# A change to a kernel

A Trainium2 kernel in Tile. Each change is traced through the code before it is run; then its result is given, and at the end why.

## The inputs

From the reference program:

~~~python
kernel_name = 'mk_perceiver_d4_seqx_r4_16a352'
~~~

The reference program's inputs, by name, type and shape:

~~~text
x: float32 [2, 64, 256]
ctx_768: float32 [2, 1024, 192]
mask_BxS2_bk0: bool [2, 1024]
L0_xattn_ln_x_g: float32 [192]
L0_xattn_ln_x_b: float32 [192]
L0_xattn_ln_l_g: float32 [256]
L0_xattn_ln_l_b: float32 [256]
L0_xattn_qn_g: float32 [64]
L0_xattn_kn_g: float32 [64]
L0_xattn_Wq: float32 [256, 256]
L0_xattn_Wkv: float32 [512, 192]
L0_xattn_Wlkv: float32 [512, 256]
L0_xattn_Wo: float32 [256, 256]
L0_xattn_bo: float32 [256]
L0_attn_Wq: float32 [256, 512]
L0_attn_Wkv: float32 [256, 128]
L0_attn_Wo: float32 [512, 256]
L0_attn_norm_w: float32 [256]
L0_attn_norm_b: float32 [256]
L0_attn_out_norm_w: float32 [256]
L0_attn_out_norm_b: float32 [256]
L0_ffn_router_w: float32 [8, 256]
L0_ffn_w1: float32 [8, 256, 512]
L0_ffn_w2: float32 [8, 512, 256]
L1_xattn_Wq: float32 [256, 256]
L1_xattn_bq: float32 [256]
L1_xattn_Wk: float32 [192, 256]
L1_xattn_bk: float32 [256]
L1_xattn_Wv: float32 [192, 256]
L1_xattn_bv: float32 [256]
L1_xattn_Wo: float32 [256, 256]
L1_xattn_bo: float32 [256]
L1_attn_W: float32 [32, 256]
L1_attn_b: float32 [32]
L1_ffn_gate_w: float32 [256, 8]
L1_ffn_w1: float32 [8, 256, 1024]
L1_ffn_b1: float32 [8, 1024]
L1_ffn_w2: float32 [8, 1024, 256]
L1_ffn_b2: float32 [8, 256]
L2_xattn_w_q: float32 [256, 1024]
L2_xattn_w_k: float32 [192, 1024]
L2_xattn_w_v: float32 [192, 1024]
L2_xattn_w_o: float32 [1024, 256]
L2_xattn_b_o: float32 [256]
L2_attn_qkv_w: float32 [256, 768]
L2_attn_qkv_b: float32 [768]
L2_attn_qn_scale: float32 [16]
L2_attn_qn_bias: float32 [16]
L2_attn_kn_scale: float32 [16]
L2_attn_kn_bias: float32 [16]
L2_attn_ttt_gate: float32 [256, 1024]
L2_attn_ttt_val: float32 [256, 1024]
L2_attn_ttt_proj: float32 [1024, 256]
L2_attn_proj_w: float32 [256, 256]
L2_attn_proj_b: float32 [256]
L2_ffn_router_w: float32 [8, 256]
L2_ffn_w_gate: float32 [8, 512, 256]
L2_ffn_w_up: float32 [8, 512, 256]
L2_ffn_w_down: float32 [8, 256, 512]
L3_xattn_Wq: float32 [256, 256]
L3_xattn_bq: float32 [256]
L3_xattn_Wk: float32 [192, 256]
L3_xattn_bk: float32 [256]
L3_xattn_Wv: float32 [192, 256]
L3_xattn_bv: float32 [256]
L3_xattn_W1: float32 [256, 512]
L3_xattn_b1: float32 [512]
L3_xattn_W2: float32 [512, 256]
L3_xattn_b2: float32 [256]
L3_attn_Wz: float32 [256, 256]
L3_attn_bz: float32 [256]
L3_attn_Wh: float32 [256, 256]
L3_attn_bh: float32 [256]
L3_ffn_Wg: float32 [256, 8]
L3_ffn_bg: float32 [8]
L3_ffn_W0: float32 [8, 256, 1024]
L3_ffn_b0: float32 [8, 1024]
L3_ffn_W1: float32 [8, 256, 1024]
L3_ffn_b1: float32 [8, 1024]
L3_ffn_W2: float32 [8, 1024, 256]
L3_ffn_b2: float32 [8, 256]
~~~

## The kernel

This version passes the check below. Parts that the changes do not touch are left out, as marked.

~~~python
from contextlib import ExitStack, contextmanager
import concourse.bass as bass
import concourse.tile as tile
from concourse import mybir
from concourse.masks import make_identity
from concourse._compat import with_exitstack
F32 = mybir.dt.float32
U8 = mybir.dt.uint8
BF16 = mybir.dt.bfloat16
U32 = mybir.dt.uint32
AF = mybir.ActivationFunctionType
ALU = mybir.AluOpType
AX = mybir.AxisListType
PSUM = bass.MemoryType.PSUM
ET = mybir.EngineType
P = 128
D = 256
NB = 2
# ... lines 19 to 37 left out
    at, places = 0, {}
# ... lines 39 to 43 left out
COL, N_COL = _places(_COL)
SMALL, N_SMALL = _places(_SMALL)
@with_exitstack
def tile_perceiver(ctx: ExitStack, tc: tile.TileContext, i: dict, out: bass.AP):
    nc = tc.nc
    const = ctx.enter_context(tc.tile_pool(name="const", bufs=1))
    xpool = ctx.enter_context(tc.tile_pool(name="x", bufs=2))
    tok = ctx.enter_context(tc.tile_pool(name="tok", bufs=2))
    small = ctx.enter_context(tc.tile_pool(name="small", bufs=4))
    wpool = ctx.enter_context(tc.tile_pool(name="w", bufs=1))
    def stage_pool(**given):
        return tc.tile_pool(reuse_waits="tile", **given)
# ... lines 56 to 67 left out
    def bank():
        return psum_now["b"].tile([P, 512], F32, tag="b", name="bank")
    def two_banks():
        return psum_now["a"].tile([P, 1024], F32, tag="a", name="two_banks")
    def stat(n=1, name="stat"):
        return small.tile([P, n], F32, tag=f"s{n}", bufs=12 if n == 1 else 4, name=name)
    turn = [0]
    def evacuate(dst, src, on_vector=False):
# ... lines 76 to 92 left out
    W_BUFS = {"w8": 6, "w4": 4, "w2": 6}
    def weight(name, index=None):
        src = i[name] if index is None else i[name][index]
# ... lines 96 to 108 left out
    ctxA = const.tile([P, NB, 2, 512], F32, name="ctxA")
    ctxB = const.tile([P, NB, 512], F32, name="ctxB")
    l1f_b2 = const.tile([8, D], F32, name="l1f_b2")
    l3f_b2 = const.tile([8, D], F32, name="l3f_b2")
    nc.scalar.dma_start(cols, i["cols"])
    nc.scalar.dma_start(ctx_gb, i["ctx_gb"])
    def row(name):
        at, n = ROW[name]
        return rows[:, at : at + n]
    def col(name, k=0):
        at, _ = COL[name]
        return cols[:, at + k : at + k + 1]
    def router(name, c):
        at, n = SMALL[name]
        return routers[:, c, at : at + n]
    ident = const.tile([P, P], F32, name="ident")
# ... lines 125 to 129 left out
    ones = const.tile([P, P], F32, name="ones")
# ... lines 131 to 135 left out
        channel_multiplier=1,
# ... lines 137 to 139 left out
        channel_multiplier=-1,
# ... lines 141 to 149 left out
    place = const.tile([P, 1], F32, name="place")
    nc.gpsimd.iota(
        place, pattern=[[0, 1]], base=0, channel_multiplier=1,
        allow_small_or_imprecise_dtypes=True,
# ... lines 154 to 157 left out
        bit = bits[:, k : k + 1]
# ... lines 159 to 168 left out
    iota8 = const.tile([P, 8], F32, name="iota8")
    nc.gpsimd.iota(
        iota8, pattern=[[1, 8]], base=0, channel_multiplier=0,
        allow_small_or_imprecise_dtypes=True,
# ... lines 173 to 175 left out
        nc.scalar.activation(junk, behind, func, scale=0.0)
    def rstd_of(var, n=1, then=None, bias=eps, scale=1.0):
        root, r = stat(n, "root"), stat(n, "rstd")
        nc.scalar.activation(root, var, AF.Sqrt, bias=bias, scale=scale)
        if then is not None:
            table_for(then, root[:, 0:1])
        nc.vector.reciprocal(r, root)
        return r
    def layernorm(src, name="xl", tag="xl", twice=False, then=None):
        st = stat(6, "bn_st")
        nc.vector.bn_stats(st, src)
        mv = stat(2, "bn_mv")
# ... lines 188 to 196 left out
        return transposed(xl, 2, on_vector=True)
    def transposed(src, n, pool=tok, tag="xT", name="xT", on_vector=False):
        t = pool.tile([P, n, P], F32, tag=tag, name=name)
        for at in range(0, n, 4):
# ... lines 201 to 210 left out
    def accumulate(dst, pairs):
        for k, (lhsT, rhs) in enumerate(pairs):
            nc.tensor.matmul(dst, lhsT, rhs, start=(k == 0), stop=(k == len(pairs) - 1))
    def residual(x, ps, bias=None):
        base = x
        if bias is not None:
            base = tok.tile([P, D], F32, tag="xb", name="x_bias")
            nc.gpsimd.tensor_tensor(base, x, bias, ALU.add)
        new = xpool.tile([P, D], F32, tag="x", name="x_new")
        nc.vector.tensor_tensor(new, ps, base, ALU.add)
        return new
    @contextmanager
    def in_written_order(behind=None):
        traced = nc.cur_bb.bb.instructions
        first = len(traced)
        last = {}
        for ins in reversed(traced):
            if ins.engine == ET.PE:
                last[ET.PE] = ins
                break
        yield last
        def put_behind(ins, other):
            tc.add_manual_dep(
                ins, other.name,
                mybir.DependencyInfo(
                    mybir.DependencyClass.NoSync, mybir.DependencyReason.DATA
                ),
                reason="in_written_order",
            )
        for ins in nc.cur_bb.bb.instructions[first:]:
            if ins.engine in (ET.PE, ET.DVE, ET.Activation, ET.Pool):
                if ins.engine in last:
                    put_behind(ins, last[ins.engine])
                elif behind and ins.engine == ET.PE:
                    for other in behind.values():
                        if other.engine != ET.Pool:
                            put_behind(ins, other)
                last[ins.engine] = ins
    def keep_busy(n, ps=None):
        if ps is None:
            ps = bank()
        for _ in range(n):
            nc.tensor.matmul(ps[:, :D], ones, ctxA[:, 0, 0, :D], start=True, stop=True)
    waiting = []
    def later(work=None):
        if waiting:
            waiting.pop()()
        if work is not None:
            waiting.append(work)
    def gate(xT, name, bias=None):
        ps = bank()
        accumulate(ps[:, :8], [(xT[:, c, :], router(name, c)) for c in range(2)])
        lg = stat(8, "logits")
# ... lines 264 to 267 left out
        best = stat(8, "best")
        nc.vector.max(best, lg)
        diff, th, w = stat(name="g_d"), stat(name="g_t"), stat(2, "top_w")
        nc.vector.tensor_tensor(diff, best[:, 0:1], best[:, 1:2], ALU.subtract)
        nc.scalar.activation(th, diff, AF.Tanh, scale=0.5)
        at = small.tile([P, 8], U32, tag="at", name="at")
        nc.vector.max_index(at, best, lg)
        atf = stat(8, "atf")
# ... lines 276 to 278 left out
        comb, second = stat(8, "comb"), stat(8, "second")
# ... lines 280 to 284 left out
        ps = bank()
        nc.tensor.transpose(ps[0:8, :P], comb, ident)
        cT = tok.tile([8, P], F32, tag="cT", name="cT")
        nc.vector.tensor_copy(cT, ps[0:8, :P])
        ps = bank()
# ... lines 290 to 292 left out
        def __init__(self, x, comb):
            self.x, self.comb = x, comb
# ... lines 295 to 302 left out
    def features(xT, w, at, n):
        ps = bank()
        for f in range(n):
            accumulate(
                ps[:, f * P : (f + 1) * P],
                [(w[:, c, (at + f) * P : (at + f + 1) * P], xT[:, c, :]) for c in range(2)],
            )
        return ps
    half = [slice(64 * n, 64 * n + 64) for n in range(2)]
    def context_values(ps, w, b, t, us=(0, 1)):
# ... lines 313 to 322 left out
        def __init__(self, v_pool, bk):
            self.kT = {}
            self.v = v_pool.tile([P, NB, 2, 4, D], F32, name="n_v")
            self.bk = bk
        def room(self, pool, pieces):
            for c, b in pieces:
                self.kT[c, b] = pool.tile([P, 2, 512], F32, name=f"n_kT{c}{b}")
# ... lines 330 to 404 left out
    def steps(work, n=9):
        for _, _ in zip(range(n), work):
            pass
    PAIRS, OVER = 4, 4
# ... lines 409 to 446 left out
        def less_sums_of(self, name):
            at = SMALL[name][0] - SMALL["l1f"][0]
            return self.less_sums[:, at : at + 8]
    class Shelf:
        def __init__(self, name, order, place, more=None, over="more"):
            self.name, self.order, self.place, self.more = name, order, place, more
            self.over = over
            self.at = {}
        def room(self, tag, n):
            if tag == "more":
                return self.more.tile([P, n], F32, name="more_w")
            return wpool.tile([P, n], F32, tag=tag, bufs=W_BUFS[tag], name=f"{self.name}_w_sb")
        def keep(self, key, t, wide):
            self.at[key] = lambda c, f: t[:, c * wide + f.start : c * wide + f.stop]
        def load(self, r):
            for n in self.order:
                src = i[f"{self.name}_w{n}"]
                _, _, chunks, wide = src.shape
                for j in range(2):
                    t = self.room(self.place(r, n), chunks * wide)
                    nc.sync.dma_start(t, src[r + PAIRS * j].rearrange("p c f -> p (c f)"))
                    self.keep((r, j, n), t, wide)
        def fetch(self, j, n, index, pool):
            src = i[f"{self.name}_w{n}"]
            _, _, chunks, wide = src.shape
            if pool is None:
                t = self.room(self.over, chunks * wide)
            else:
                t = pool.tile([P, chunks * wide], F32, name=f"m_w{n}")
            nc.gpsimd.indirect_dma_start(
                t, None, src.rearrange("e p c f -> (e p) (c f)"),
                bass.IndirectOffsetOnAxis(ap=index[:, j : j + 1], axis=0),
                bounds_check=8 * P - 1, oob_is_err=False,
            )
            self.keep((OVER, j, n), t, wide)
    def quarter_tile(j):
        return slice(j * 32, j * 32 + 32), j
    class Level:
        def __init__(self, name, act, width, gated, least, biases=None, b2=None, bias=None):
            self.name, self.act, self.width, self.gated = name, act, width, gated
            self.least, self.step = least, 64 - least
            self.biases, self.b2, self.bias = biases, b2, bias
        def room_for_sums(self):
            low, high = slice(0, 512), slice(512, 1024)
            ps = two_banks()
            if self.width == 512:
                return [[(ps[:, low], 1, low, 0), (ps[:, high], 1, high, 1)]]
            if not self.gated:
                return [[(ps[:, low], 1, low, 0), (ps[:, high], 1, high, 1)]]
            other = two_banks()
            return [
                [(ps[:, low], 1, low, 0), (ps[:, high], 0, low, 2)],
                [(other[:, low], 1, high, 1), (other[:, high], 0, high, 3)],
            ]
        def tiles_of(self, equal):
            if equal:
                return [(slice(j * 64, j * 64 + 64), j) for j in range(2)]
            if self.least == 0:
                return [(slice(0, P), 1)]
            return [(quarter_tile(j)[0], min(j, 1)) for j in range(4)]
    def experts(level, x, shelf, pool, over_pool, fill):
        count, width, name = consts.count, level.width, level.name
        turns = width // 512
        from_slot = pool.tile([P, OVER + 1, P], F32, name="from_slot")
        pick = pool.tile([P, PAIRS, P], F32, name="m_pick")
        slot_w = pool.tile([P, PAIRS, P], F32, name="slot_w")
        cT = tok.tile([8, P], F32, tag="cT", name="cT")
        acc = bank()[:, :D]
        xg, hT, y, own, prods, split = {}, {}, {}, {}, {}, {}
# ... lines 516 to 534 left out
        def gates(r, half, h):
            if r not in prods:
                prods[r] = pool.tile([P, width], F32, name="m_prod", bufs=2)
            if not level.gated:
                for k, (part, _, _, _) in enumerate(half):
                    nc.scalar.activation(prods[r][:, k * 512 : k * 512 + 512], part, level.act)
                return
            g = pool.tile([P, 512], F32, name="m_g", bufs=2)
            nc.scalar.activation(g, half[0][0], level.act)
            nc.vector.tensor_tensor(
                prods[r][:, h * 512 : h * 512 + 512], half[1][0], g, ALU.mult
            )
        def gather(r, chosen=None):
            ps = bank()
            for c in range(2):
                nc.tensor.matmul(
                    ps[:, c * P : (c + 1) * P], xl[:, c * P : (c + 1) * P],
                    pick[:, r] if chosen is None else chosen, start=True, stop=True,
                )
            xg[r] = pool.tile([P, 2, P], F32, name="m_xg", bufs=2)
            nc.scalar.copy(xg[r].rearrange("p c s -> p (c s)"), ps[:, : 2 * P])
        def turn(r, k):
            if k == 0:
                hT[r] = pool.tile([P, width // P, P], F32, name="m_hT", bufs=2)
            ps = bank()
            for f in range(4):
                nc.tensor.transpose(
                    ps[:, f * P : (f + 1) * P],
                    prods[r][:, (4 * k + f) * P : (4 * k + f + 1) * P], ident,
                )
            dst = hT[r][:, 4 * k : 4 * k + 4].rearrange("p f s -> p (f s)")
            if k or turns == 1:
                nc.vector.tensor_copy(dst, ps)
            else:
                nc.scalar.copy(dst, ps)
# ... lines 570 to 577 left out
        def take_y(r, ps):
            y[r] = pool.tile([P, D], F32, name="m_y", bufs=2)
            nc.scalar.copy(y[r], ps[:, :D])
# ... lines 581 to 583 left out
        def scatter(r):
            nc.tensor.matmul(
                acc, from_slot[:, r], y[r], start=(r == 0 and level.b2 is None),
                stop=(r >= PAIRS - 1), skip_group_check=True,
            )
        def read_split(r):
            split[r] = nc.values_load(
                split_at[0:1, r : r + 1], engines=[ET.PE], min_val=0, max_val=1,
                skip_runtime_bounds_check_because="a comparison wrote it",
            )
# ... lines 594 to 600 left out
        with in_written_order() as done:
# ... lines 602 to 604 left out
            xT = tok.tile([P, 2, P], F32, tag="xT", name="xT")
# ... lines 606 to 611 left out
            xl = tok.tile([P, D], F32, tag="xl", name="xl")
# ... lines 613 to 615 left out
            lg, best = stat(8, "logits"), stat(8, "best")
# ... lines 617 to 624 left out
            at = small.tile([P, 8], U32, tag="at", name="at")
            nc.vector.max_index(at, best, lg)
            atf = stat(8, "atf")
            nc.vector.tensor_copy(atf, at)
            first, second, mask = (pool.tile([P, 8], F32, name=f"m_m{k}") for k in range(3))
# ... lines 630 to 633 left out
            away = pool.tile([P, 8], F32, name="m_away")
            nc.vector.tensor_scalar(away, mask, 1024.0, -1024.0, ALU.mult, ALU.add)
            diff, th, w = stat(name="g_d"), stat(name="g_t"), stat(2, "top_w")
# ... lines 637 to 644 left out
            pos, number, limit = (
                pool.tile([P, 8], F32, name=n) for n in ("m_pos", "m_number", "m_limit")
            )
            equal = pool.tile([P, PAIRS], F32, name="m_equal")
            split_at = small.tile([P, PAIRS], U32, tag="split", name="split")
# ... lines 650 to 659 left out
            def picked(r):
                nc.vector.tensor_scalar(
                    pick[:, r], count, pos[:, PAIRS + r : PAIRS + r + 1], None, ALU.is_equal
                )
                nc.vector.scalar_tensor_tensor(
                    pick[:, r, :64], count[:, :64], pos[:, r : r + 1], pick[:, r, :64],
                    ALU.is_equal, ALU.add,
                )
# ... lines 668 to 693 left out
            comb = stat(8, "comb")
# ... lines 695 to 708 left out
            more = pool.tile([P, 8], F32, name="m_more")
# ... lines 710 to 714 left out
            sums = level.room_for_sums()
        def ways_back():
            ps = bank()
            for k in range(PAIRS):
                nc.tensor.transpose(ps[:, k * P : (k + 1) * P], slot_w[:, k], ident)
            nc.scalar.copy(from_slot[:, :PAIRS].rearrange("p r s -> p (r s)"), ps)
            if level.b2 is not None:
                ps = bank()
                nc.tensor.transpose(ps[0:8, :P], comb, ident)
                nc.scalar.copy(cT, ps[0:8, :P])
        def open_sums(r):
            sums = level.room_for_sums()
# ... lines 727 to 730 left out
        def over_features():
# ... lines 732 to 752 left out
            place = stat(2, "place_over")
# ... lines 754 to 757 left out
            over, over_w, one_w = (
                pool.tile([P, P], F32, name=n) for n in ("over", "over_w", "one_w")
# ... lines 760 to 773 left out
            sums = level.room_for_sums()
# ... lines 775 to 789 left out
        def over_outputs(index):
            for k in range(turns):
                turn(OVER, k)
            po = bank()
# ... lines 794 to 798 left out
        seen = done
        for h, half in enumerate(sums):
            by_tiles(0, seen, lambda tiles: hidden(0, half, tiles))
            with in_written_order() as seen:
# ... lines 803 to 805 left out
                if half is sums[-1]:
# ... lines 807 to 812 left out
                    sums = open_sums(1)
        for r in range(1, PAIRS):
            for h, half in enumerate(sums):
                by_tiles(r, seen, lambda tiles: hidden(r, half, tiles))
                with in_written_order() as seen:
# ... lines 818 to 820 left out
                    if h == len(sums) - 1:
                        if r + 1 < PAIRS:
                            gather(r + 1)
                        po = bank()
            by_tiles(r - 1, seen, lambda tiles: out_of(r - 1, po, tiles))
            with in_written_order() as seen:
# ... lines 827 to 829 left out
                if r + 1 < PAIRS:
                    sums = open_sums(r + 1)
                if r == PAIRS - 1:
                    some = nc.values_load(
                        any_over[0:1, 0:1],
                        engines=[ET.PE, ET.Activation, ET.DVE, ET.Pool],
                        min_val=0, max_val=1,
                        skip_runtime_bounds_check_because="a comparison wrote it",
                    )
                else:
                    scatter(r - 1)
        with tc.If(some == 0) as none:
            pass
        with none.Else():
            with in_written_order(seen):
                index = over_features()
        with in_written_order(seen) as seen:
            scatter(PAIRS - 2)
            fill(4)
            po = bank()
        by_tiles(PAIRS - 1, seen, lambda tiles: out_of(PAIRS - 1, po, tiles))
        with in_written_order() as seen:
            take_y(PAIRS - 1, po)
            fill(5)
            scatter(PAIRS - 1)
        with tc.If(some == 0) as none:
            pass
        with none.Else():
# ... lines 858 to 863 stand in the diff
        name="l0x_prep", bufs=2
    ) as prep, in_written_order():
        xh = pool.tile([P, NB, 2, 4, CD + 1], F32, name="xh")
        cx_dram = i["ctx"].rearrange("p (b n t) d -> p b n t d", b=NB, n=2)
        wv = pool.tile([CH + 1, 2, D], F32, name="l0x_wv")
        m8 = pool.tile([P, NB, NK], U8, name="m8")
        wk = weight("l0x_wk")
        wlkv = weight("l0x_wlkv")
        wq = weight("l0x_wq")
        for b in range(NB):
            nc.sync.dma_start(ctxA[:, b], i["ctxA"][:, b])
# ... lines 875 to 880 left out
        nc.sync.dma_start(m8, i["mask"].partition_broadcast(P))
# ... lines 882 to 887 left out
        nc.sync.dma_start(l3f_b2, i["l3f_b2"])
# ... lines 889 to 907 left out
        parts = list(enumerate((slice(0, P), half[0])))
        LAT = 4
        groups = [(b, t) for b in range(NB) for t in (0, 2)]
        mv, rstd, kq, rn = {}, {}, {}, {}
# ... lines 912 to 931 left out
        def statistics(g):
            b, t = groups[g]
            mv[g] = small.tile([P, 4, 2], F32, tag="cx_mv", name="cx_mv")
            for k in range(4):
                st = stat(6, "bn_st")
# ... lines 937 to 965 left out
        def sums(g):
# ... lines 967 to 1037 left out
        def softmax(k):
            main, extra = sc[k]
            b, _ = k
# ... lines 1041 to 1064 left out
        def weigh(k):
            b, _ = k
            po = bank()
# ... lines 1068 to 1100 left out
        ps = bank()
# ... lines 1102 to 1185 left out
        ps = bank()
# ... lines 1187 to 1189 left out
    kv1.room(ahead1.enter_context(stage_pool(name="l1x_k", bufs=1)), pieces)
    fill = [kv1.keys(0, 0), kv1.keys(0, 1), kv1.keys(1, 0), kv1.values(1, 2)]
    steps(fill[0], 3)
    with psum(2, 4), stage_pool(name="l0a", bufs=1) as pool, in_written_order():
        wq, wkv, wo = weight("l0a_wq"), weight("l0a_wkv"), weight("l0a_wo")
        xl = layernorm(x, twice=True, then=AF.Exp)
        xlT = pool.tile([P, 2, P], F32, name="l0a_xT")
        base = tok.tile([P, D], F32, tag="xb", name="x_bias")
        nc.gpsimd.tensor_tensor(base, x, row("l0a_ob"), ALU.add)
        steps(fill[1], 2)
        ps = bank()
# ... lines 1201 to 1206 left out
        ps = features(xlT, wkv, 0, 1)
# ... lines 1208 to 1219 left out
        ps = bank()
# ... lines 1221 to 1281 left out
        ps = bank()
# ... lines 1283 to 1288 left out
        st, mv = stat(6, "bn_st"), stat(2, "bn_mv")
# ... lines 1290 to 1302 left out
    with psum(2, 4), stage_pool(name="l0f", bufs=2) as pool:
# ... lines 1304 to 1329 left out
        at = COL[bq][0]
# ... lines 1331 to 1385 left out
        def turn(u, k, busy=0):
            t = u % 4
            pT[u, k] = att.tile(
                [P, 4, P], F32, tag=f"pT{t}{k}", bufs=1 if 2 * k + 1 <= t else 2,
                name="pT",
            )
            ps = bank()
            keep_busy(busy, ps)
            turn_into(ps, u, k)
            return ps
# ... lines 1396 to 1411 left out
            wide = att.tile([P, 4, 32], F32, tag="wide", bufs=2, name="wide")
# ... lines 1413 to 1423 left out
        def weigh(g, k, wide=None):
# ... lines 1425 to 1436 left out
        def heads_of(g, weighed=None):
# ... lines 1438 to 1495 left out
        ahead.enter_context(stage_pool(name="l3x_v", bufs=1, side="right")), "l3x_bk"
    )
    kv3.wv = weight("l3x_wv")
    fill = [kv3.values_of(0, 0), kv3.values_of(0, 1), kv3.values(0, 2), kv3.values(1, 0)]
    with psum(3, 2), stage_pool(name="l1x", bufs=1) as pool, stage_pool(
        name="l1x_att", bufs=3
    ) as att:
# ... lines 1503 to 1506 left out
        ps = bank()
# ... lines 1508 to 1510 left out
    consts = Counting(ctx.enter_context(stage_pool(name="counting", bufs=1)))
# ... lines 1512 to 1515 left out
    shelf = Shelf(
        "l1f", (1, 2), lambda r, n: "more" if (r, n) in ((1, 2), (2, 1)) else "w8",
        bias_scope.enter_context(stage_pool(name="l1f_more", bufs=4)),
    )
# ... lines 1520 to 1752 left out
    ) as nsp:
# ... lines 1754 to 1836 left out
        def opened(w, inT, more=(), ps=None, feats=range(8)):
            if ps is None:
                ps = two_banks()
            for f in feats:
                terms = [(w[:, c, f * P : (f + 1) * P], inT[:, c, :]) for c in range(2)]
                terms += [(chunk(rows_, f), e) for rows_, e in more]
                for k, (lhsT, rhs) in enumerate(terms):
                    nc.tensor.matmul(
                        chunk(ps, f), lhsT, rhs, start=(f % 4 == 0 and k == 0), stop=False,
                        skip_group_check=True,
                    )
            return ps
        def closed(ps, rows_, e):
            for f in range(8):
                nc.tensor.matmul(
                    chunk(ps, f), chunk(rows_, f), e, start=False, stop=True,
                    skip_group_check=True,
# ... lines 1854 to 1868 left out
        parts = [slice(0, 512), slice(512, 1024)]
        def hidden(a, bps, sig, s, hT, then=None, olds=None):
# ... lines 1871 to 1896 left out
        class Chain:
            def __init__(self, name, gram, m, part):
                self.name, self.m = name, m
                self.n = nsp.tile([P, P], F32, tag=f"{name}_n", bufs=1, name="ns_n0")
                nc.scalar.copy(self.n, gram)
                junk = nsp.tile([P, P], F32, tag="j", bufs=1, name="ns_junk")
                nc.vector.scalar_tensor_tensor(
                    junk, gram, 1.0, m, ALU.mult, ALU.mult, accum_out=part
                )
# ... lines 1906 to 1964 left out
        for step in range(STEPS):
            sig, s, hT = act("sig", "sig"), act("s", "s"), act(f"hT{step}", f"hT{step}")
# ... lines 1967 to 2058 left out
        hT = act("h", "h")
        hidden(a, bps, act("sg1", "sig"), act("s", "s"), hT)
        ps = bank()
        for k, old in enumerate(past):
            over_features(chunk(ps, k), old["hT"], hT)
# ... lines 2064 to 2066 left out
        for c in range(2):
            accumulate(
                chunk(ps, c),
                [(w_proj[:, f, c * P : (c + 1) * P], chunk(hT, f)) for f in range(8)]
                + [(chunk(old["y"], c), chunk(cross, k)) for k, old in enumerate(past)],
            )
        oT = pool.tile([P, D], F32, tag="dp0", name="l2t_oT")
        nc.scalar.copy(oT, ps[:, :D])
        ps = bank()
        accumulate(ps[:, :D], [(chunk(oT, c), w_out[:, c, :]) for c in range(2)])
        x = residual(x, ps[:, :D], row("l2t_pb"))
    kv3.room(ahead.enter_context(stage_pool(name="l3x_k2", bufs=1)), [(0, 1), (1, 1)])
    more_scope = ExitStack()
    shelf = Shelf(
        "l2f", (1, 2), lambda r, n: "w8" if n == 1 else "w4" if r < 1 else "more",
        more_scope.enter_context(stage_pool(name="l2f_more", bufs=5)),
    )
# ... lines 2084 to 2091 stand in the diff
            steps(last, (0, 2, 1, 1, 0, 0)[k])
            steps(rest, (0, 0, 0, 0, 2, 2)[k])
            keep_busy((1, 0, 1, 1, 0, 0)[k])
        x = experts(Level("l2f", AF.Silu, 512, True, 32), x, shelf, pool, pool, fill_l2f)
    more_scope.close()
    with psum(3, 2), stage_pool(name="l3x", bufs=1) as pool, stage_pool(
        name="l3x_att", bufs=3
    ) as att:
        wq, w1, w2, wz, wh = l3x_w
# ... lines 2101 to 2103 left out
        hT = [pool.tile([P, P], F32, name=f"l3x_hT{f}") for f in range(4)]
        with in_written_order():
            ps = [bank(), bank()]
            for c in range(2):
                for f in range(4):
                    nc.tensor.matmul(
                        ps[f % 2][:, f // 2 * P : (f // 2 + 1) * P],
                        w1[:, c, f * P : (f + 1) * P], oT[:, c, :],
                        start=(c == 0 and f < 2), stop=(c == 1), skip_group_check=True,
                    )
            for f in range(4):
                src = ps[f % 2][:, f // 2 * P : (f // 2 + 1) * P]
                if f % 2:
                    nc.scalar.activation(
                        hT[f], src, AF.Relu, bias=col("l3x_b1", f), scale=1.0
                    )
                else:
                    nc.vector.tensor_scalar(
                        hT[f], src, col("l3x_b1", f), 0.0, ALU.add, ALU.max
                    )
            ps = bank()
            accumulate(ps[:, :D], [(hT[f], w2[:, f, :]) for f in range(4)])
# ... lines 2126 to 2135 stand in the diff
            keep_busy(3)
            xlT = turned_rows(xl)
            keep_busy(1)
            psz = features(xlT, wz, 0, 2)
            psh = features(xlT, wh, 0, 2)
            z = pool.tile([P, 2, P], F32, name="l3a_z")
            a = pool.tile([P, 2, P], F32, name="l3a_a")
            u = pool.tile([P, 2, P], F32, name="l3a_u")
            h = pool.tile([P, 2, P], F32, name="l3a_h")
            nbz = stat(2, "l3a_nbz")
# ... lines 2146 to 2148 left out
            for c in range(2):
                nc.scalar.activation(
                    z[:, c, :], psz[:, c * P : (c + 1) * P], AF.Sigmoid, bias=col("l3a_bz", c), scale=1.0
                )
                nc.scalar.activation(
                    a[:, c, :], psz[:, c * P : (c + 1) * P], AF.Sigmoid, bias=nbz[:, c : c + 1],
                    scale=-1.0,
# ... lines 2156 to 2161 left out
            for c in range(2):
                for b in range(NB):
                    r = slice(b * S, (b + 1) * S)
                    nc.vector.tensor_tensor_scan(
                        h[:, c, r], a[:, c, r], u[:, c, r], 0.0, ALU.mult, ALU.add
                    )
            keep_busy(7)
            ps = bank()
            for c in range(2):
# ... lines 2171 to 2182 stand in the diff
    import numpy as np
    g = {k: np.asarray(v) for k, v in inputs.items()}
    def rows_first(w, p=128):
        *lead, r, n = w.shape
        k = len(lead)
        w = w.reshape(*lead, r // p, p, n)
        return w.transpose(*range(k), k + 1, k, k + 2)
    def column(v):
        return v.reshape(-1, 128).T
    def two_parts(w):
        return np.stack([w[:128], np.concatenate([w[128:], w[128:]])], axis=1)
    def turned(w):
        return np.roll(w.reshape(*w.shape[:-1], -1, 128), 64, axis=-1).reshape(w.shape)
    def both(w):
        parts = [v.reshape(*v.shape[:-1], -1, 128) for v in (w, turned(w))]
        return np.stack(parts, axis=-2).reshape(*w.shape[:-1], -1)
    def two_parts_turned(w):
        t = turned(w)
        return np.stack([w[:128], t[:128], np.concatenate([w[128:], t[128:]])], axis=1)
    def flat(a):
        return a.reshape(*a.shape[:-2], -1)
    a = {}
    a["x"] = g["x"].reshape(128, 256)
    ctx = g["ctx_768"].reshape(2048, 192)
    a["ctx"] = ctx.reshape(16, 128, 192).transpose(1, 0, 2)
    a["ctxA"] = ctx.T[:128].reshape(128, 2, 2, 512)
    a["ctxB"] = ctx.T[128:].reshape(64, 2, 2, 512).transpose(2, 0, 1, 3).reshape(128, 2, 512)
# ... lines 2210 to 2238 left out
    a["l1f_bs"] = np.zeros((64, 512), np.float32)
    for h in range(2):
        a["l1f_bs"][32 * h : 32 * h + 8] = g[p + "b1"].reshape(8, 2, 512)[:, h]
    p = "L2_xattn_"
    a["l2x_wq"] = rows_first(g[p + "w_q"])
    wk = g[p + "w_k"].T
    a["l2x_wk"] = rows_first(np.concatenate([wk, wk[:, 128:]], axis=1))
    a["l2x_wv"] = rows_first(g[p + "w_v"], 96)
    a["l2x_wo"] = rows_first(g[p + "w_o"])
    p = "L2_attn_"
    a["l2t_qkv"] = rows_first(g[p + "qkv_w"])
    a["l2t_gate"] = rows_first(g[p + "ttt_gate"])
    a["l2t_val"] = rows_first(g[p + "ttt_val"])
    a["l2t_proj"] = rows_first(g[p + "ttt_proj"])
    a["l2t_projT"] = rows_first(g[p + "ttt_proj"].T)
    a["l2t_pw"] = rows_first(g[p + "proj_w"])
    p = "L2_ffn_"
    up = np.concatenate([g[p + "w_gate"], g[p + "w_up"]], axis=1)
    a["l2f_w1"] = rows_first(up.transpose(0, 2, 1))
    a["l2f_w2"] = rows_first(g[p + "w_down"].transpose(0, 2, 1))
    p = "L3_xattn_"
    a["l3x_wq"] = rows_first(both(g[p + "Wq"]))
    a["l3x_wk"] = two_parts_turned(g[p + "Wk"])
    a["l3x_wv"] = two_parts(g[p + "Wv"])
    a["l3x_w1"] = rows_first(g[p + "W1"])
    a["l3x_w2"] = rows_first(g[p + "W2"])
    p = "L3_attn_"
# ... lines 2266 to 2280 stand in the diff
            g["L3_ffn_Wg"], g["L1_attn_W"].T,
        ],
        axis=1,
    ))
    row = {
        "l0x_bo": g["L0_xattn_bo"], "l0a_ow": g["L0_attn_out_norm_w"],
        "l0a_ob": g["L0_attn_out_norm_b"], "l1x_bo": g["L1_xattn_bo"], "l1a_b": g["L1_attn_b"],
        "l2x_bo": g["L2_xattn_b_o"], "l2t_qkvb": g["L2_attn_qkv_b"],
        "l2t_pb": g["L2_attn_proj_b"], "l3x_b2": g["L3_xattn_b2"], "l3f_bg": g["L3_ffn_bg"],
    }
    a["rows"] = np.concatenate([row[name] for name, _ in _ROW])
    by_head = lambda n: np.stack([np.tile(g[f"L2_attn_{m}_{n}"], 8) for m in ("qn", "kn")], axis=1)
    twice = lambda v: np.concatenate([v, v]).reshape(128, 1)
    col = {
# ... lines 2295 to 2299 left out
        "l1x_bq": column(both(g["L1_xattn_bq"])), "l1x_bk": column(both(g["L1_xattn_bk"])),
        "l1x_bv": column(g["L1_xattn_bv"]),
        "l3x_bq": column(both(g["L3_xattn_bq"])), "l3x_bk": column(both(g["L3_xattn_bk"])),
        "l3x_bv": column(g["L3_xattn_bv"]), "l3x_b1": column(g["L3_xattn_b1"]),
        "l3a_bz": column(g["L3_attn_bz"]), "l3a_bh": column(g["L3_attn_bh"]),
        "l2t_scale": by_head("scale"), "l2t_bias": by_head("bias"),
# ... lines 2306 to 2323 left out
~~~

## The check

Each version is built for the chip and then run in the instruction-level simulator with its race detector on. The run must end, and the outputs must be finite and agree with the reference within bounds. A version can fail by a data race, a semaphore race, a deadlock, NaN or inf, wrong values, a read of memory that it has not written, or a refusal by the build. The simulator fills memory that was never written with NaN and refuses most reads of bytes that still belong to an earlier tile. Tile gives a tile its slot at its first write; tiles of one tag take their slots in the order in which the code first writes them, while other ready work may be reordered; a deadlock over slots is found when the kernel is built. The race detector takes semaphore waits and drains, with what follows from them, as order. Queue order serves between TensorE's matmuls and transposes, except in the row-tile case below; on another engine it does not order a compute instruction's write after an earlier compute instruction's read, whatever the distance. It also counts as data races, when nothing orders them, two engines on one PSUM bank and 32-partition quadrant, reads included; two matmuls from different row tiles of one tiling mode into one bank and quadrant; and two Pool instructions in which different Q7 cores both read or both write the same 16 partitions, the cores being counted from each operand's start partition. A wait on an engine's compute instruction covers its earlier compute instructions. Most reads of SBUF or PSUM bytes last written under another tensor's name are refused, padding included.

## Change 1, to the kernel above

~~~diff
--- before.py
+++ after.py
@@ -858,6 +858,300 @@
             with in_written_order(seen):
                 over_outputs(index)
         return residual(x, acc)
+    GROUPS = (4, 2, 1)
+    class LoneLevel:
+        def __init__(self, name, act, unit, gated, pool, rows_of_biases, b2=None, bias=None):
+            self.name, self.act, self.unit, self.gated = name, act, unit, gated
+            self.hidden = unit // 2 if gated else unit
+            self.b2, self.bias = b2, bias
+            self.slots = pool.tile([P, P], F32, name="slots0")
+            nc.gpsimd.iota(
+                self.slots, pattern=[[1, P]], base=0, channel_multiplier=0,
+                allow_small_or_imprecise_dtypes=True,
+            )
+            self.bit5, self.bit6 = (pool.tile([P, P], F32, name=f"bit{k}") for k in (5, 6))
+            for t, n in ((self.bit5, 32), (self.bit6, 64)):
+                nc.gpsimd.iota(
+                    t, pattern=[[0, P // 2 // n], [-n, 2], [0, n]], base=0, channel_multiplier=0,
+                    allow_small_or_imprecise_dtypes=True,
+                )
+            self.biases = {}
+            self.pool, self.rows_of_biases = pool, rows_of_biases
+            row_of = pool.tile([P, 1], F32, name="row_of")
+            nc.vector.scalar_tensor_tensor(
+                row_of, consts.p32, 33.0, consts.p, ALU.mult, ALU.subtract
+            )
+            self.owner = {}
+            for g in GROUPS:
+                t = pool.tile([P, P], F32, name=f"owner{g}")
+                nc.gpsimd.iota(
+                    t, pattern=[[P // g, g], [0, P // g]], base=0, channel_multiplier=0,
+                    allow_small_or_imprecise_dtypes=True,
+                )
+                nc.vector.tensor_scalar(t, t, row_of, None, ALU.is_equal)
+                self.owner[g] = t
+        def load(self, e):
+            t = self.pool.tile([P, self.unit], F32, name="lone_bs", bufs=4)
+            for k in range(4):
+                nc.sync.dma_start(t[32 * k : 32 * k + 4], self.rows_of_biases[:, e])
+            self.biases[e] = t
+    class LoneShelf:
+        def __init__(self, name, place, more=None):
+            self.name, self.place, self.more = name, place, more
+            self.w1, self.w2 = {}, {}
+        def room(self, tag, n):
+            if tag == "more":
+                return self.more.tile([P, n], F32, name="more_w")
+            return wpool.tile([P, n], F32, tag=tag, bufs=W_BUFS[tag], name=f"{self.name}_w_sb")
+        def load(self, e):
+            src = i[f"{self.name}_w1"]
+            self.w1[e] = []
+            for c in range(2):
+                t = self.room(self.place(e), src.shape[3])
+                nc.sync.dma_start(t, src[e, :, c])
+                self.w1[e].append(t)
+            src = i[f"{self.name}_w2"]
+            self.w2[e] = self.room(self.place(e), src.shape[2] * src.shape[3])
+            nc.sync.dma_start(self.w2[e], src[e].rearrange("p c f -> p (c f)"))
+    def lone_experts(level, x, shelf, pool, fill):
+        name, unit, hidden = level.name, level.unit, level.hidden
+        blocks = hidden // P
+        last_e = 7
+        acc, turned = bank()[:, :D], bank()
+        pairs = [two_banks() for _ in range(unit // 256)]
+        sums = [t[:, k : k + 512] for t in pairs for k in (0, 512)]
+        cT = tok.tile([8, P], F32, tag="cT", name="cT")
+        slot_w = pool.tile([P, 8, P], F32, name="slot_w")
+        from_slot = pool.tile([P, 8, P], F32, name="from_slot")
+        pick, xg, prods, hT, y, split = {}, {}, {}, {}, {}, {}
+        def fill_all(*banks):
+            for ps in banks:
+                nc.tensor.matmul(ps, ones, ctxA[:, 0, 0], start=True, stop=True)
+        def picked(e):
+            pick[e] = pool.tile([P, P], F32, name="m_pick", bufs=8)
+            nc.vector.tensor_scalar(
+                pick[e], level.slots, pos[:, e : e + 1], None, ALU.is_equal
+            )
+        def weighed(e):
+            k = slice(e, e + 1)
+            t = slot_w[:, e]
+            nc.vector.scalar_tensor_tensor(
+                t, level.bit5, less64[:, k], level.slots, ALU.mult, ALU.add
+            )
+            nc.vector.scalar_tensor_tensor(t, level.bit6, less128[:, k], t, ALU.mult, ALU.add)
+            nc.vector.tensor_scalar(t, t, pos[:, k], comb[:, k], ALU.is_equal, ALU.mult)
+        def gather(e):
+            ps = bank()
+            for c in range(2):
+                nc.tensor.matmul(
+                    ps[:, c * P : (c + 1) * P], xl[:, c * P : (c + 1) * P], pick[e],
+                    start=True, stop=True,
+                )
+            return ps
+        def take_x(e, ps):
+            xg[e] = pool.tile([P, 2, P], F32, name="m_xg", bufs=2)
+            nc.scalar.copy(xg[e].rearrange("p c s -> p (c s)"), ps[:, : 2 * P])
+        def read_split(e):
+            split[e] = nc.values_load(
+                split_at[0:1, e : e + 1], engines=[ET.PE], min_val=0, max_val=2,
+                skip_runtime_bounds_check_because="a comparison wrote it",
+            )
+        def by_groups(e, behind, work, none=None):
+            with tc.If(split[e] == 2) as quarters:
+                with in_written_order(behind):
+                    work(4)
+            with quarters.Else():
+                with tc.If(split[e] == 1) as halves:
+                    with in_written_order(behind):
+                        work(2)
+                with halves.Else():
+                    with in_written_order(behind):
+                        work(1)
+        def features(e, g):
+            w = P // g
+            each = 4 // g * unit
+            n = min(512, each)
+            for k in range(each // n):
+                rows_ = slice(32 * k, 32 * k + 4)
+                nc.tensor.matmul(
+                    sums[k][:, :n], level.owner[g][rows_],
+                    level.biases[e][rows_, :n], start=True, stop=False,
+                    skip_group_check=True,
+                )
+            for k in range(each // n):
+                for c in range(2):
+                    for j in range(g):
+                        at = j * each + k * n
+                        nc.tensor.matmul(
+                            sums[k][j * w : j * w + w, :n], xg[e][:, c, :w],
+                            shelf.w1[e][c][:, at : at + n], start=False, stop=(c == 1),
+                            skip_group_check=True,
+                        )
+        def gates(e, h):
+            if h == 0:
+                prods[e] = pool.tile([P, 4, hidden], F32, name="m_prod", bufs=2)
+            both = [s.rearrange("p (b u) -> p b u", u=unit) for s in sums]
+            half = prods[e][:, 2 * h : 2 * h + 2]
+            g = pool.tile([P, 2, hidden], F32, name="m_g", bufs=2)
+            for k in range(2):
+                src = both[2 * h + k]
+                nc.scalar.activation(g[:, k : k + 1], src[:, :, :hidden], level.act)
+                nc.vector.tensor_tensor(
+                    half[:, k : k + 1], src[:, :, hidden:], g[:, k : k + 1], ALU.mult
+                )
+        def turn(e, ps, h):
+            flat = prods[e][:, 2 * h : 2 * h + 2].rearrange("p b u -> p (b u)")
+            for m in range(2 * blocks):
+                nc.tensor.transpose(
+                    ps[:, m * P : (m + 1) * P], flat[:, m * P : (m + 1) * P], ident
+                )
+        def take_turned(e, ps, h):
+            if h == 0:
+                hT[e] = pool.tile([P, 8, P], F32, name="m_hT")
+            dst = hT[e][:, 4 * h : 4 * h + 4].rearrange("p f s -> p (f s)")
+            if h == 0:
+                nc.vector.tensor_copy(dst, ps)
+            else:
+                nc.scalar.copy(dst, ps)
+        def outputs(e, g, ps):
+            w, n = P // g, 4 // g * blocks
+            for m in range(n):
+                for j in range(g):
+                    at = (j * n + m) * D
+                    nc.tensor.matmul(
+                        ps[j * w : j * w + w, :D], hT[e][:, m, j * w : j * w + w],
+                        shelf.w2[e][:, at : at + D], start=(m == 0), stop=(m == n - 1),
+                        skip_group_check=True,
+                    )
+        def take_y(e, ps):
+            y[e] = pool.tile([P, D], F32, name="m_y", bufs=2)
+            nc.scalar.copy(y[e], ps[:, :D])
+        def scatter(e):
+            nc.tensor.matmul(
+                acc, from_slot[:, e], y[e], start=False, stop=(e == last_e),
+                skip_group_check=True,
+            )
+        def ways_back(h):
+            ps = bank()
+            for k in range(4):
+                nc.tensor.transpose(ps[:, k * P : (k + 1) * P], slot_w[:, 4 * h + k], ident)
+            nc.scalar.copy(from_slot[:, 4 * h : 4 * h + 4].rearrange("p r s -> p (r s)"), ps)
+        with in_written_order() as done:
+            ps = bank()
+            for c in range(2):
+                nc.tensor.transpose(ps[:, c * P : (c + 1) * P], x[:, c * P : (c + 1) * P], ident)
+            xT = tok.tile([P, 2, P], F32, tag="xT", name="xT")
+            st, mv = stat(6, "bn_st"), stat(2, "bn_mv")
+            nc.vector.bn_stats(st, x)
+            nc.vector.bn_aggr(mv, st)
+            nc.vector.tensor_copy(xT.rearrange("p c t -> p (c t)"), ps[:, :D])
+            r_ = rstd_of(mv[:, 1:2], 1, level.act)
+            fill_all(sums[0])
+            xl = tok.tile([P, D], F32, tag="xl", name="xl")
+            nc.vector.tensor_scalar(xl, x, mv[:, 0:1], r_, ALU.subtract, ALU.mult)
+            ps = bank()
+            accumulate(ps[:, :8], [(xT[:, c, :], router(name, c)) for c in range(2)])
+            lg, best = stat(8, "logits"), stat(8, "best")
+            nc.vector.scalar_tensor_tensor(
+                lg, consts.less_sums_of(name), mv[:, 0:1], ps[:, :8], ALU.mult, ALU.add
+            )
+            if level.bias is None:
+                nc.vector.tensor_scalar(lg, lg, r_, None, ALU.mult)
+            else:
+                nc.vector.scalar_tensor_tensor(lg, lg, r_, level.bias, ALU.mult, ALU.add)
+            nc.vector.max(best, lg)
+            at = small.tile([P, 8], U32, tag="at", name="at")
+            nc.vector.max_index(at, best, lg)
+            atf = stat(8, "atf")
+            nc.vector.tensor_copy(atf, at)
+            first, second, mask = (pool.tile([P, 8], F32, name=f"m_m{k}") for k in range(3))
+            nc.vector.tensor_scalar(first, iota8, atf[:, 0:1], None, ALU.is_equal)
+            nc.vector.scalar_tensor_tensor(
+                mask, iota8, atf[:, 1:2], first, ALU.is_equal, ALU.add
+            )
+            away = pool.tile([P, 8], F32, name="m_away")
+            nc.vector.tensor_scalar(away, mask, 1024.0, -1025.0, ALU.mult, ALU.add)
+            diff, th, w = stat(name="g_d"), stat(name="g_t"), stat(2, "top_w")
+            nc.vector.tensor_tensor(diff, best[:, 0:1], best[:, 1:2], ALU.subtract)
+            nc.scalar.activation(th, diff, AF.Tanh, scale=0.5)
+            fill_all(*sums[1:3])
+            ps = bank()
+            nc.tensor.matmul(ps[:, 8:16], ones, mask, start=True, stop=True)
+            nc.tensor.matmul(ps[:, :8], consts.upto, mask, start=True, stop=False)
+            nc.tensor.matmul(ps[:, :8], ident, away, start=False, stop=True)
+            fill_all(*sums[3:])
+            less64, less128, wide, pos = (
+                pool.tile([P, 8], F32, name=n) for n in ("m_64", "m_128", "m_wide", "m_pos")
+            )
+            split_at = small.tile([P, 8], U32, tag="split", name="split")
+            nc.vector.tensor_copy(pos, ps[:, :8])
+            picked(0)
+            for t, n in ((less64, 32.0), (less128, 64.0)):
+                nc.vector.tensor_scalar(t, ps[:, 8:16], n, None, ALU.is_le)
+            nc.vector.scalar_tensor_tensor(wide, less64, 1.0, less128, ALU.mult, ALU.add)
+            nc.vector.tensor_copy(split_at, wide)
+            take_x(0, gather(0))
+            read_split(0)
+            picked(1)
+            take_x(1, gather(1))
+            nc.vector.tensor_scalar(w[:, 0:1], th, 0.5, 0.5, ALU.mult, ALU.add)
+            nc.vector.tensor_scalar(w[:, 1:2], th, -0.5, 0.5, ALU.mult, ALU.add)
+            nc.vector.tensor_scalar(second, iota8, atf[:, 1:2], None, ALU.is_equal)
+            comb = stat(8, "comb")
+            nc.vector.tensor_scalar(comb, first, w[:, 0:1], None, ALU.mult)
+            nc.vector.scalar_tensor_tensor(comb, second, w[:, 1:2], comb, ALU.mult, ALU.add)
+            for e in range(4):
+                if e > 1:
+                    picked(e)
+                weighed(e)
+            fill_all(turned)
+        by_groups(0, done, lambda g: features(0, g))
+        with in_written_order() as seen:
+            gates(0, 0)
+            ways_back(0)
+            ps = bank()
+            nc.tensor.transpose(ps[0:8, :P], comb, ident)
+            nc.scalar.copy(cT, ps[0:8, :P])
+            nc.tensor.matmul(acc, cT, level.b2, start=True, stop=False, skip_group_check=True)
+            gates(0, 1)
+            read_split(1)
+        for e in range(8):
+            if e < last_e:
+                by_groups(e + 1, seen, lambda g: features(e + 1, g))
+            with in_written_order() as seen:
+                if e < last_e:
+                    gates(e + 1, 0)
+                else:
+                    fill(4)
+                ps = bank()
+                turn(e, ps, 0)
+                take_turned(e, ps, 0)
+                if e < last_e:
+                    gates(e + 1, 1)
+                if e == 0:
+                    for k in range(4, 8):
+                        picked(k)
+                        weighed(k)
+                elif e == 1:
+                    ways_back(1)
+            with tc.If(split[e] == 0):
+                with in_written_order(seen):
+                    turn(e, turned, 1)
+            with in_written_order() as seen:
+                if e:
+                    scatter(e - 1)
+                take_turned(e, turned, 1)
+                if e + 2 < 8:
+                    take_x(e + 2, gather(e + 2))
+                    read_split(e + 2)
+                po = bank()
+            by_groups(e, seen, lambda g: outputs(e, g, po))
+            with in_written_order() as seen:
+                take_y(e, po)
+        with in_written_order(seen):
+            fill(5)
+            scatter(last_e)
+        return residual(x, acc)
     ahead1 = ExitStack()
     kv1 = NarrowKeysAhead(ahead1.enter_context(stage_pool(name="l1x_v", bufs=1)), "l1x_bk")
     with psum(2, 4), stage_pool(name="l0x", bufs=1) as pool, stage_pool(
@@ -2084,8 +2378,9 @@
     for r in range(PAIRS):
         shelf.load(r)
     l3x_w = [weight(n) for n in ("l3x_wq", "l3x_w1", "l3x_w2", "l3a_wz", "l3a_wh")]
-    last_shelf = Shelf("l3f", (1, 0, 2), lambda r, n: "more" if r % 2 else "w8", over="w8")
+    last_shelf = LoneShelf("l3f", lambda e: "more" if e // 2 % 2 else "w8")
     last_shelf.load(0)
+    last_shelf.load(1)
     with psum(2, 4), stage_pool(name="l2f", bufs=1) as pool:
         last, rest = kv3.keys(1, 0), kv3.keys(1, 1)
         def fill_l2f(k):
@@ -2126,10 +2421,12 @@
         x = residual(x, ps[:, :D], row("l3x_b2"))
     ahead.close()
     last_shelf.more = ctx.enter_context(stage_pool(name="l3f_more", bufs=6))
-    last_shelf.load(1)
-    last_const = ctx.enter_context(stage_pool(name="l3f_const", bufs=1))
-    l3f_bs = last_const.tile([P, 512], F32, name="l3f_bs")
-    nc.sync.dma_start(l3f_bs, i["l3f_bs"])
+    last_shelf.load(2)
+    last_shelf.load(3)
+    last_level = LoneLevel(
+        "l3f", AF.Silu, 512, True, ctx.enter_context(stage_pool(name="l3f_const", bufs=1)),
+        i["l3f_bs"], l3f_b2, row("l3f_bg"),
+    )
     with psum(2, 4), stage_pool(name="l3a", bufs=1) as pool:
         with in_written_order():
             xl = layernorm(x, then=AF.Sigmoid)
@@ -2171,12 +2468,13 @@
                 nc.tensor.transpose(ps[:, c * P : (c + 1) * P], h[:, c, :], ident)
             keep_busy(1)
             x = residual(x, ps[:, :D])
-    last_shelf.load(2)
-    last_shelf.load(3)
+    for e in range(8):
+        if e > 3:
+            last_shelf.load(e)
+        last_level.load(e)
     with psum(2, 4), stage_pool(name="l3f", bufs=1) as pool:
-        x = experts(
-            Level("l3f", AF.Silu, 1024, True, 0, biases=l3f_bs, b2=l3f_b2, bias=row("l3f_bg")),
-            x, last_shelf, pool, None, lambda k: keep_busy((1, 4, 2, 2, 2, 1)[k]),
+        x = lone_experts(
+            last_level, x, last_shelf, pool, lambda k: keep_busy((1, 4, 2, 2, 2, 1)[k])
         )
     nc.sync.dma_start(out, x)
 def layout(inputs):
@@ -2266,15 +2564,14 @@
     a["l3a_wz"] = rows_first(g[p + "Wz"].T)
     a["l3a_wh"] = rows_first(g[p + "Wh"].T)
     p = "L3_ffn_"
-    a["l3f_w0"] = rows_first(g[p + "W0"])
-    a["l3f_w1"] = rows_first(g[p + "W1"])
+    def by_quarters(gate, up):
+        parts = [v.reshape(*v.shape[:-1], 4, 1, 256) for v in (gate, up)]
+        return np.concatenate(parts, axis=-2).reshape(*gate.shape[:-1], -1)
+    a["l3f_w1"] = rows_first(by_quarters(g[p + "W1"], g[p + "W0"]))
     a["l3f_w2"] = rows_first(g[p + "W2"])
     a["l3f_b2"] = g[p + "b2"]
-    a["l3f_bs"] = np.zeros((128, 512), np.float32)
-    for k, name in enumerate(("b1", "b0")):
-        for h in range(2):
-            at = 32 * (2 * k + h)
-            a["l3f_bs"][at : at + 8] = g[p + name].reshape(8, 2, 512)[:, h]
+    bs = by_quarters(g[p + "b1"], g[p + "b0"]).reshape(8, 4, 512)
+    a["l3f_bs"] = bs.transpose(1, 0, 2)
     a["routers"] = rows_first(np.concatenate(
         [
             g["L0_ffn_router_w"].T, g["L1_ffn_gate_w"], g["L2_ffn_router_w"].T,
~~~

### Trace

1. The diff, hunk by hunk.
- Hunk 1 adds `LoneLevel` (tiles `slots0`, `bit5`, `bit6`, `owner4/2/1`, `lone_bs` with `bufs=4`), `LoneShelf` (tags `w8`, `more_w`) and `lone_experts` (PSUM tags `a`, `b`; `m_pick`, `m_xg`, `m_prod`, `m_g`, `m_hT`, `m_y`; nested `tc.If`).
- Hunk 2 swaps the shelf type and loads experts 0 and 1 early.
- Hunk 3 loads experts 2 and 3 into `l3f_more` (`bufs=6`) and builds the level.
- Hunk 4 loads weights 4 to 7 and biases 0 to 7, then calls `lone_experts` under `psum(2, 4)`.
- Hunk 5 lays `l3f_w1` out as [8,128,2,2048] and `l3f_bs` as [4,8,512].

2. Numbers: `unit` = 512, `hidden` = 256, `blocks` = 2. `range(unit // 256)` makes 2 tiles of tag `a`, so `sums` is 4 banks.

3. PSUM slots. The body of `psum` is left out. Two tiles of two banks and four single banks fill the 8 banks, which fits `psum(2, 4)`. `acc` and `turned` hold two `b` slots for most of the stage, leaving two that rotate. In each trip `ps` (turn), the `gather` bank and `po` are each read at once by a copy, so two suffice. `po` is first written inside `by_groups`; the gather bank and turn bank before it are already read out by then.

4. Weight slots. Each expert takes three tiles of 2048 floats, 8 KiB a partition. `e // 2 % 2` sends experts 0, 1, 4, 5 to `w8` (6 slots) and 2, 3, 6, 7 to `more` (6 slots). Expert 4 needs three of the slots of experts 0 and 1, freed after their `features` and `outputs`. Expert 6 needs three of those of experts 2 and 3. Does a waiting load on the sync queue block something the release needs? Written order is: bs0 to bs3, w4, bs4, w5, bs5, w6, bs6, w7, bs7. w4 waits for `outputs(0)` at the latest, which needs only bs0, bs1 and weights 0, 1. bs4 waits for `features(0)`. w6 waits for `outputs(2)` at the latest, which follows `features(3)` and needs bs3 only. w7 waits for `outputs(3)`, after `features(4)`, whose w4 and bs4 stand earlier. No cycle forms.

5. Bias matmuls in `features`. g=4: `each` = 512, one matmul, rows 0:4, into `sums[0]`. g=2: `each` = 1024, k = 0, 1. g=1: `each` = 2048, k = 0 to 3, rows 0:4, 32:36, 64:68, 96:100. These are four row tiles, each into its own bank `sums[k]`. The weight matmuls that follow use all 128 rows, another tiling mode, so the row-tile race does not apply. `load` writes `t[32 * k : 32 * k + 4]` for all four k, exactly the rows read.

6. Bias values. The definition of `consts.p32` is left out. If it is the quadrant start, `row_of` = 33·p32 − p would be 1024 at p=32; if it is p mod 32, `row_of` at p = 32k+q is 33q − 32k − q = 32(q − k). The second reading is tested. g=4, k=0: slot group j has value 32j, so row q=j is picked, and group j computes quarter j (`at = j * 512`). g=2: values 0 and 64, so q = k or k+2; group j, bank k holds quarter 2j+k. g=1: value 0, q = k. All three agree with `at`, so the construction is coherent under that reading.

7. Accumulation bits in `sums[k]`. The bias matmul has `start=True` and writes 128 partitions by 512 columns, so all bits are set again. The weight matmuls add per column group. In `outputs`, `start=(m == 0)` for each j lands on its own quadrants (w = 32, 64, 128); the Trainium skill, PSUM — Partial Sum Buffer, states that such a clear covers the bank only on the quadrants written, so the groups stay independent.

8. Unwritten reads. `gates` reads all four `sums` even when g=4 wrote one. `fill_all(sums[0])`, `fill_all(*sums[1:3])` and `fill_all(*sums[3:])` write finite sums first. `take_turned(e, turned, 1)` always reads `turned`, which `fill_all(turned)` writes. The stale parts are unused: g=4 has n = 2 and reads `hT` blocks 0, 1 (bank 0); g=2 has n = 4 and reads blocks 0 to 3 (banks 0, 1); g=1 reads all 8, with the second half turned under `split[e] == 0`. The `w2` chunk j·n+m equals hidden block of quarter 2j + m//2 for g=2, as laid out.

9. Routing. `pos` = inclusive count + 1024·mask − 1025, so chosen tokens get 0-based slots and others go below −896. Three matmuls share the bank: columns 8:16 are complete before the second `start=True` clears bits, and data stays. `consts.upto` is left out. `split` = 2 for counts up to 32, 1 up to 64, else 0. In `weighed`, g=4 gives s − 32·bit5 − 64·bit6 = s mod 32; g=2 gives s mod 64; g=1 gives s. So `scatter` sums all groups per token. `outputs` fills all 128 rows of `po`, and empty slots carry weight 0 against finite values.

10. SBUF slots. `m_hT` has the pool's single slot: `hT[e+1]` is first written after `outputs(e)`, its last reader. `prods[e+1]` is written while `prods[e]` lives; `prods[e-1]` ended with the conditional turn of trip e−1, so 2 slots hold. `xg[e+2]` needs `xg[e]`, freed by `features(e)`. `y[e]` needs `y[e-2]`, scattered in trip e−1. `m_pick` has 8 slots. `pick[4..7]` and `slot_w[:, 4:8]` are written in trip 0, `ways_back(1)` in trip 1, ahead of `scatter(4)`. `split[e]` is read before each use.

11. Engines on one bank. In `gates` ScalarE reads `src[:, :, :hidden]` and VectorE reads the other half of the same bank; the multiply needs `g`, which orders them. The next bias matmul into that bank overwrites bytes both read, a write after read on one tile. Each vector op takes one PSUM input. The Pool iotas span 128 partitions from 0 and write different tiles.

12. Space at the last stage, per partition: `m_pick` 4 KiB, `slot_w` and `from_slot` 8, `m_xg` 2, `m_prod` 8, `m_g` 4, `m_hT` 4, `m_y` 2, about 32 KiB. The constant pool holds 6 × 512 B and 8 KiB of biases, against 2 KiB before, and lives through `l3a`. The total cannot be formed. `fill(4)` and `fill(5)` take a rotating bank outside any conditional.

13. Weighing. No fault follows from the printed lines. The open risks, in rank: SBUF space with the larger `l3f_const`, then slot handling for loads that wait for tiles whose last reads lie inside nested conditionals, then the unseen `p32`. The riskiest new access is the unconditional read of `turned` and of the unused `sums` banks, closed by the `fill_all` lines. The forecast is a pass.

Verdict before the run: it passes the check (chance of passing: 62 in 100).

### Result

The version passed the check.

## Why change 1 passed

A near version read memory that it had not written, or went out of bounds:

~~~text
RuntimeError: Attempt to read data for psum tensor two_banks_6144 (id: 523) accessed memory that's potentially conflicting with
  - two_banks_5680 (line 71, id: 492)
~~~

From that version to this one (the hunks that bear on the fault; 2 others are left out):

~~~diff
--- before.py
+++ after.py
@@ -918,9 +918,14 @@
         blocks = hidden // P
         last_e = 7
-        acc = bank()[:, :D]
+        acc, turned = bank()[:, :D], bank()
+        pairs = [two_banks() for _ in range(unit // 256)]
+        sums = [t[:, k : k + 512] for t in pairs for k in (0, 512)]
         cT = tok.tile([8, P], F32, tag="cT", name="cT")
         slot_w = pool.tile([P, 8, P], F32, name="slot_w")
         from_slot = pool.tile([P, 8, P], F32, name="from_slot")
-        pick, xg, sums, prods, hT, y, split = {}, {}, {}, {}, {}, {}, {}
+        pick, xg, prods, hT, y, split = {}, {}, {}, {}, {}, {}
+        def fill_all(*banks):
+            for ps in banks:
+                nc.tensor.matmul(ps, ones, ctxA[:, 0, 0], start=True, stop=True)
         def picked(e):
             pick[e] = pool.tile([P, P], F32, name="m_pick", bufs=8)
@@ -963,11 +968,4 @@
                     with in_written_order(behind):
                         work(1)
-        def room_for_sums(e):
-            if unit == 512:
-                a, b = two_banks(), two_banks()
-                sums[e] = [a[:, :512], a[:, 512:], b[:, :512], b[:, 512:]]
-            else:
-                a = two_banks()
-                sums[e] = [a[:, :512], a[:, 512:]]
         def features(e, g):
             w = P // g
@@ -993,5 +991,5 @@
             if h == 0:
                 prods[e] = pool.tile([P, 4, hidden], F32, name="m_prod", bufs=2)
-            both = [s.rearrange("p (b u) -> p b u", u=unit) for s in sums[e]]
+            both = [s.rearrange("p (b u) -> p b u", u=unit) for s in sums]
             half = prods[e][:, 2 * h : 2 * h + 2]
             g = pool.tile([P, 2, hidden], F32, name="m_g", bufs=2)
@@ -1049,5 +1047,5 @@
             nc.vector.tensor_copy(xT.rearrange("p c t -> p (c t)"), ps[:, :D])
             r_ = rstd_of(mv[:, 1:2], 1, level.act)
-            fill(0)
+            fill_all(sums[0])
             xl = tok.tile([P, D], F32, tag="xl", name="xl")
             nc.vector.tensor_scalar(xl, x, mv[:, 0:1], r_, ALU.subtract, ALU.mult)
@@ -1077,10 +1075,10 @@
             nc.vector.tensor_tensor(diff, best[:, 0:1], best[:, 1:2], ALU.subtract)
             nc.scalar.activation(th, diff, AF.Tanh, scale=0.5)
-            fill(1)
+            fill_all(*sums[1:3])
             ps = bank()
             nc.tensor.matmul(ps[:, 8:16], ones, mask, start=True, stop=True)
             nc.tensor.matmul(ps[:, :8], consts.upto, mask, start=True, stop=False)
             nc.tensor.matmul(ps[:, :8], ident, away, start=False, stop=True)
-            fill(2)
+            fill_all(*sums[3:])
             less64, less128, wide, pos = (
                 pool.tile([P, 8], F32, name=n) for n in ("m_64", "m_128", "m_wide", "m_pos")
@@ -1107,5 +1105,5 @@
                     picked(e)
                 weighed(e)
-            room_for_sums(0)
+            fill_all(turned)
         by_groups(0, done, lambda g: features(0, g))
         with in_written_order() as seen:
@@ -1118,5 +1116,4 @@
             gates(0, 1)
             read_split(1)
-            room_for_sums(1)
         for e in range(8):
             if e < last_e:
@@ -1127,7 +1124,7 @@
                 else:
                     fill(4)
-                turned = [bank(), bank()]
-                turn(e, turned[0], 0)
-                take_turned(e, turned[0], 0)
+                ps = bank()
+                turn(e, ps, 0)
+                take_turned(e, ps, 0)
                 if e < last_e:
                     gates(e + 1, 1)
@@ -1140,9 +1137,9 @@
             with tc.If(split[e] == 0):
                 with in_written_order(seen):
-                    turn(e, turned[1], 1)
+                    turn(e, turned, 1)
             with in_written_order() as seen:
                 if e:
                     scatter(e - 1)
-                take_turned(e, turned[1], 1)
+                take_turned(e, turned, 1)
                 if e + 2 < 8:
                     take_x(e + 2, gather(e + 2))
@@ -1152,6 +1149,4 @@
             with in_written_order() as seen:
                 take_y(e, po)
-                if e + 2 < 8:
-                    room_for_sums(e + 2)
         with in_written_order(seen):
             fill(5)
~~~

The weakest place is the set of PSUM reads that run on every path while their writes are conditional. `gates` reads all four `sums` banks. `features` writes `each // n` of them: 1 under `work(4)`, 2 under `work(2)`, 4 under `work(1)`. `take_turned(e, turned, 1)` likewise always reads a bank that `turn` writes only under `split[e] == 0`.

The rule comes from the check: most reads of bytes last written under another tensor's name are refused. In the near version `room_for_sums(e)` took two fresh `two_banks()` tiles for each expert. On the narrow paths the banks not written still held an earlier tile. The message shows this: a read of `two_banks_6144` conflicts with `two_banks_5680`. It names no instruction; the reader is likely the activation in `gates`.

The passing version takes `pairs` once, and `fill_all(sums[0])`, `fill_all(*sums[1:3])` and `fill_all(*sums[3:])` write all four banks under that name before the first `gates`. `fill_all(turned)` does the same for `turned`. The near version's fresh `turned[1]` would likely have failed the same way (not run). The stale parts are not used: `outputs` reads `hT` blocks 0 and 1 for g=4 and 0 to 3 for g=2. On a chip the near version would read whatever the bank held into unused blocks; its effect there is not run.

The trace in hindsight. The forecast was right. Step 8 decided it: it paired the unconditional reads in `gates` and `take_turned` with the `fill_all` writes, the same lines that the near version lacked.

The pass settles the space doubt of steps 12 and 13 and the slot release after nested conditionals. It shows that the unseen `consts.upto` gives right values on the paths the inputs took; which of `work(4)`, `work(2)`, `work(1)` ran is not shown.

Step 3 rested on the left-out body of `psum`, step 6 on a guessed reading of `p32`, and step 9 on the unseen `upto` being an inclusive count.

To carry over. When a branch writes only part of a PSUM tile and the code after the branch reads all of it, check that the same tile, under the same name, was written in full on every path before that read; a fresh tile taken each trip loses that cover.
